# A change to a kernel

A Trainium2 kernel in raw Bass. Each change is traced through the code before it is run; then its result is given, and at the end why.

## The inputs

From the reference program:

~~~python
kernel_name = 'mk_adaln_d1_jaxref_r4_1d2b17'
_drawn_inputs = setup_inputs
def setup_inputs(seed: int=0):
    np.random.seed(seed)
    _w = jnp.asarray
    def _L0_attn_setup():
        import jax, jax.numpy as jnp
        import numpy as np
        HIDDEN = 1024
        HEAD_DIM = 128
        N_Q_HEADS = 32
        N_KV_HEADS = 8
        SLIDING_WINDOW = 256
        ROPE_THETA = 10000.0
        BATCH, SEQ = (1, 512)
        def _rope(t, pos):
            d = t.shape[-1]
            half = d // 2
            inv_freq = ROPE_THETA ** (-jnp.arange(half, dtype=jnp.float32) / half)
            ang = pos[:, None].astype(jnp.float32) * inv_freq[None, :]
            cos = jnp.cos(ang)[None, :, None, :]
            sin = jnp.sin(ang)[None, :, None, :]
            t1, t2 = (t[..., :half], t[..., half:])
            return jnp.concatenate([t1 * cos - t2 * sin, t1 * sin + t2 * cos], axis=-1)
        key = jax.random.key(seed)
        ks = jax.random.split(key, 5)
        w_scale = HIDDEN ** (-0.5)
        return {'x': jax.random.normal(ks[0], (BATCH, SEQ, HIDDEN), jnp.float32), 'wq': jax.random.normal(ks[1], (HIDDEN, N_Q_HEADS * HEAD_DIM), jnp.float32) * w_scale, 'wk': jax.random.normal(ks[2], (HIDDEN, N_KV_HEADS * HEAD_DIM), jnp.float32) * w_scale, 'wv': jax.random.normal(ks[3], (HIDDEN, N_KV_HEADS * HEAD_DIM), jnp.float32) * w_scale, 'wo': jax.random.normal(ks[4], (N_Q_HEADS * HEAD_DIM, HIDDEN), jnp.float32) * w_scale}
    _L0_attn_in = _L0_attn_setup()
    def _L0_ffn_setup():
        import jax, jax.numpy as jnp
        import numpy as np
        N_EXPERTS = 8
        TOP_K = 2
        D_MODEL = 1024
        RANK = 64
        key = jax.random.key(seed)
        k0, k1, k2, k3 = jax.random.split(key, 4)
        inputs = jax.random.normal(k0, (4, 512, D_MODEL), dtype=jnp.float32)
        gate_w = jax.random.normal(k1, (N_EXPERTS, D_MODEL), dtype=jnp.float32) * 0.02
        lora_A = jax.random.normal(k2, (N_EXPERTS, RANK, D_MODEL), dtype=jnp.float32) * 0.02
        lora_B = jax.random.normal(k3, (N_EXPERTS, D_MODEL, RANK), dtype=jnp.float32) * 0.02
        return {'inputs': inputs, 'gate_w': gate_w, 'lora_A': lora_A, 'lora_B': lora_B}
    _L0_ffn_in = _L0_ffn_setup()
    _L0_c = _w((lambda *s: np.random.randn(*s).astype(np.float32) * 0.05)(4, 1024))
    _L0_wmod = _w((lambda *s: np.random.randn(*s).astype(np.float32) * 0.05)(1024, 6 * 1024) * 1024 ** (-0.5))
    _d = {'L0_attn_x': _L0_attn_in['x'], 'L0_attn_wq': _L0_attn_in['wq'], 'L0_attn_wk': _L0_attn_in['wk'], 'L0_attn_wv': _L0_attn_in['wv'], 'L0_attn_wo': _L0_attn_in['wo'], 'L0_ffn_gate_w': _L0_ffn_in['gate_w'], 'L0_ffn_lora_A': _L0_ffn_in['lora_A'], 'L0_ffn_lora_B': _L0_ffn_in['lora_B'], 'L0_c': _L0_c, 'L0_wmod': _L0_wmod}
    _x0 = _d['L0_attn_x']
    _d['L0_attn_x'] = jax.random.normal(jax.random.fold_in(jax.random.key(seed), 1), (4, 512, 1024), dtype=_x0.dtype)
    del _x0
    return _d
def setup_inputs(seed=0):
    import zlib
    import numpy as np
    out = dict(_drawn_inputs(seed))
    spreads = {}
    factors = {'L0_ffn_gate_w': 3.524, 'L0_ffn_lora_A': 3.049, 'L0_ffn_lora_B': 3.055}
    for name, (base, spread) in spreads.items():
        noise = np.random.default_rng([zlib.crc32(name.encode()), seed]).standard_normal(out[name].shape)
        drawn = base * np.exp(spread * noise) if base else spread * noise
        out[name] = jnp.asarray(drawn.astype(out[name].dtype))
    for name, factor in factors.items():
        out[name] = (out[name] * factor).astype(out[name].dtype)
    return out
~~~

## The kernel

This version passes the check below. Parts that the changes do not touch are left out, as marked.

~~~python
from contextlib import ExitStack
import numpy as np
import concourse.bass as bass
from concourse import mybir
F32 = mybir.dt.float32
F32R = mybir.dt.float32r
U32 = mybir.dt.uint32
ALU = mybir.AluOpType
ACT = mybir.ActivationFunctionType
P = 128
BATCH, SEQ, D = 4, 512, 1024
HEADS, KV = 32, 8
# ... lines 13 to 20 left out
E, R = 8, 64
ET = E * R // P
TILES = BATCH * QT
# ... lines 24 to 37 left out
    half = HD // 2
# ... lines 39 to 52 left out
def adaln_block(nc, x, wq, wk, wv, wo, gate_wT, lora_aT, lora_bT, c, wmod, cos, sin, mask, ident, iota, out):
# ... lines 54 to 62 left out
    with ExitStack() as top:
        def sb(stack, name, shape, dt=F32):
            return stack.enter_context(nc.sbuf_tensor(name, shape, dt))
        def sem(name):
            return top.enter_context(nc.semaphore(name))
        bank = [top.enter_context(nc.psum_tensor(f"bank{i}", [P, 512], F32)) for i in range(8)]
# ... lines 69 to 144 left out
        def dve_late_gate(eng, q, row, mabs, msgn):
# ... lines 146 to 148 left out
            eng.tensor_scalar(mabs, raw, -1.0, None, ALU.mult).then_inc(s_gt, 1)
            eng.tensor_scalar(msgn, raw, 0.0, 2.0, ALU.is_ge, ALU.mult).then_inc(s_gt, 1)
            eng.wait_ge(s_gt, v + 2)
            eng.tensor_tensor(mabs, mabs, raw, ALU.max).then_inc(s_gt, 1)
            eng.tensor_scalar(msgn, msgn, -1.0, None, ALU.add).then_inc(s_gt, 1)
# ... lines 154 to 156 left out
            eng.tensor_tensor(row, msgn, mabs, ALU.mult).then_inc(s_gs, 1)
        def dve_late_columns(eng, q):
# ... lines 159 to 161 left out
            for j in range(4):
                dst = modT[1][:, :, s, 2 * j:2 * j + 2].rearrange("p b c -> p c b")
                eng.tensor_scalar(dst, src[:, j, :, 0:BATCH], float(s), None, ALU.add).then_inc(s_mod1, 1)
        def p0_dve(eng):
# ... lines 166 to 169 left out
            eng.tensor_scalar(c_sig[:], c_sig[:], 1.0, None, ALU.add).then_inc(s_sil, 1)
# ... lines 171 to 173 left out
            eng.tensor_tensor(c_in[:], c_in[:], c_sig[:], ALU.mult).then_inc(s_sil, 1)
# ... lines 175 to 180 left out
            for s in range(2):
                for j in range(2):
                    dst = modT[0][:, :, s, 4 * j:4 * j + 4].rearrange("p b c -> p c b")
                    eng.tensor_scalar(dst, src[:, 2 * s + j, :, 0:BATCH], float(s), None, ALU.add).then_inc(s_mod0, 1)
# ... lines 185 to 214 left out
        def pe_late_turn(eng, q, row):
            eng.wait_ge(s_mr1, q - 1)
            for cc in range(2):
                m = eng.transpose(bank[6][:, cc * P:(cc + 1) * P], row[:, cc * P:(cc + 1) * P], ident_t[:])
            m.then_inc(s_mt1, 1)
        def p0_pe(eng):
# ... lines 221 to 234 left out
            for cc in range(4):
                m = eng.transpose(bank[1][:, cc * P:(cc + 1) * P], swapped[0][:, cc * P:(cc + 1) * P], ident_t[:])
# ... lines 237 to 241 left out
            for k in range(KT):
# ... lines 243 to 247 left out
                mk = mm3(eng, bank[0][:], sl(w_k, lambda t: t[:, k, :]), sl(hT, lambda t: t[:, k, :]), k == 0, k == KT - 1)
                if k == KT - 1:
                    mk.then_inc(s_proj, 1)
                mq = mm3(eng, bank[1][:], sl(w_q, lambda t: t[:, k, 0:HD]), sl(hT, lambda t: t[:, k, :]), k == 0, k == KT - 1)
# ... lines 252 to 254 left out
            for h in range(1, GQ):
# ... lines 256 to 258 left out
                pe_project(eng, 0, f"Q{h}", w_q, slice(h * HD, (h + 1) * HD), 1 - h % 2, {}, gate)
            pe_v(eng, 0, False)
        p1 = ExitStack()
        def sl(pair, f):
            return tuple(f(t) for t in pair)
        def split_pair(stack, name, shape):
            return sb(stack, name + "_hi", shape, F32R), sb(stack, name + "_lo", shape, F32R)
# ... lines 266 to 374 left out
        def sp_tile_store(eng, b, t):
            eng.wait_ge(s_llo, b * QT + t + 2)
            for z, tile in enumerate((l_hi, l_lo)):
                eng.dma_start(hT_d[z][bass.ds((b + 1) * P, P), :, t * P:(t + 1) * P], tile[:].bitcast(F32)).then_inc(s_hst, 16)
        def sp_direct_group(eng, n, before_o=None):
# ... lines 380 to 386 left out
        def sp_fetch_ko(eng, n, before_o=None):
# ... lines 388 to 407 left out
        def lora_chunk(c):
            kind, j = ("a", c) if c < 4 else ("b", c - 4)
            raw = lora_aT if kind == "a" else lora_bT
            cols = slice(j * 1024, (j + 1) * 1024)
# ... lines 412 to 444 left out
        def sp_split_group(eng, n, before_q=lambda: None, before_last=lambda: None):
# ... lines 446 to 489 left out
        def chunk(j):
            slot = (1 + j) % 2
            if j == 4:
                dst = sl(w_v, lambda w: w[:])
            elif j < 4:
                dst = sl(w_q, lambda w: w[:, 2 * j:2 * j + 2, :])
            elif j == 5:
                dst = sl(w_k, lambda w: w[:])
            else:
                dst = sl(w_o, lambda w: w[:, j - 6, :])
            src = stage[slot][:]
            if len(dst[0].shape) == 3:
                src = src.rearrange("p (k n) -> p k n", n=dst[0].shape[2])
# ... lines 503 to 553 left out
        def mm3(eng, o, st, mv_, start, stop):
            eng.matmul(o, st[0], mv_[0], start=start, stop=False)
            eng.matmul(o, st[0], mv_[1], start=False, stop=False)
            return eng.matmul(o, st[1], mv_[0], start=False, stop=stop)
        def pe_project(eng, n, name, w, cols, bk, waits, between=lambda k: None):
            bank_free(eng, n, name)
            for k in range(KT):
                if k in waits:
                    eng.wait_ge(*waits[k])
                m = mm3(eng, bank[bk][:], sl(w, lambda t: t[:, k, cols]), sl(hT, lambda t: t[:, k, :]), k == 0, k == KT - 1)
# ... lines 564 to 575 left out
        def pe_wo(eng, n, half, direct):
# ... lines 577 to 588 left out
            for h in range(GQ):
                m = mm3(eng, wo_bank(half)[:], sl(qo, lambda q: q[:, h, t * P:(t + 1) * P]),
                        sl(w_o, lambda w: w[:, h, c * 512:(c + 1) * 512]), h == 0, h == GQ - 1)
            m.then_inc(s_wo, 1)
        OBANK = bank[7]
        def pe_scores(eng, n, u):
# ... lines 595 to 601 left out
            if i == 0:
                q_hi, q_lo = sl(qo, lambda q: q[:, h, 0:P])
# ... lines 604 to 607 left out
            mm3(eng, SBANK[u % 3][:, 0:cols], sl(qo, lambda q: q[:, h, i * P:(i + 1) * P]),
                sl(kt_, lambda k: k[:, kts[0] * P:kts[0] * P + cols]), True, True).then_inc(s_S, 1)
# ... lines 610 to 616 left out
        def pe_values(eng, n, i):
# ... lines 618 to 623 left out
            for b, kt in enumerate(kts):
                m = mm3(eng, OBANK[:], sl(v_, lambda v: v[:, kt, :]), sl(pT[i % 2], lambda p: p[:, b, :]), b == 0, b == len(kts) - 1)
# ... lines 626 to 629 left out
        def pe_attention(eng, n, k_at, k_direct, b1=None, o_direct=True):
            for u in range(UNITS):
# ... lines 632 to 641 left out
                if u in k_at:
# ... lines 643 to 650 left out
                    m = mm3(eng, bank[0][:], sl(w_k, lambda t: t[:, k, :]), sl(hT, lambda t: t[:, k, :]), k == 0, k == KT - 1)
# ... lines 652 to 664 left out
        def pe_qv(eng, n, direct, tile=None, part=None):
            for h in range(GQ):
# ... lines 667 to 676 left out
                pe_project(eng, n, f"Q{h}", w_q, slice(h * HD, (h + 1) * HD), 1 - h % 2, waits, between)
# ... lines 678 to 695 left out
        def pe_v_chunk(eng, k):
            return mm3(eng, bank[1][:], sl(w_v, lambda t: t[:, k, :]), sl(hT, lambda t: t[:, k, :]), k == 0, k == KT - 1)
        def pe_ln_chunk(eng, b1, k, bk, depth=2):
# ... lines 699 to 719 left out
        def pe_groups(eng, b, ln, direct=True):
# ... lines 721 to 744 left out
        def act_rope(eng, n, r, split, between=lambda: None):
# ... lines 746 to 773 left out
        def act_project_split(eng, n, tile=None):
# ... lines 775 to 795 left out
        def act_project(eng, n, batch_done=None, tile=None, part=None, pair=None):
# ... lines 797 to 832 left out
        def act_attention(eng, n, b, more=True, tail=lambda: None, late_v=True):
# ... lines 834 to 922 left out
        def dve_rope(eng, n, r, split=False):
# ... lines 924 to 932 left out
            eng.tensor_tensor(rotated[slot][:], bk[:], cos_t[:], ALU.mult).then_inc(s_dve, 1)
            eng.tensor_tensor(swapped[slot][:], swapped[slot][:], sin_t[:], ALU.mult).then_inc(s_rs, 1)
            eng.wait_ge(s_rs, 5 * n + r + 1)
            eng.wait_ge(s_dve, 5 * n + r + 1)
            eng.tensor_tensor(rotated[slot][:], rotated[slot][:], swapped[slot][:], ALU.add).then_inc(s_ra, 1)
# ... lines 938 to 951 left out
        def dve_wo(eng, n, half):
            t, cc = divmod(half, 2)
            eng.wait_ge(s_wo, 8 * n + half + 2)
            a = acc[:, t, cc * 512:(cc + 1) * 512]
            eng.tensor_tensor(a, wo_bank(half)[:], a, ALU.add).then_inc(s_wor, 1)
# ... lines 957 to 961 left out
        def dve_mask(eng, n, u):
# ... lines 963 to 966 left out
            add = mask_t[:, 3 * P - w:3 * P]
            if u < GQ:
                add = prob[:, u, 0:P]
                eng.tensor_tensor(add, SBANK[u % 3][:, P:2 * P], mask_t[:, 2 * P:3 * P], ALU.add).then_inc(s_m0, 1)
                eng.wait_ge(s_m0, GQ * n + u + 1)
            plain(eng.tensor_tensor_reduce(prob[:, u % GQ, 0:w], SBANK[u % 3][:, 0:w], add, -SCALE, FAR,
                                     ALU.add, ALU.min, nbias[:, u:u + 1])).then_inc(s_msk, 1)
# ... lines 974 to 976 left out
        def dve_normalise(eng, n, u):
            eng.wait_ge(s_rl, UNITS * n + u + 1)
            tile = prob[:, u % GQ, 0:P * len(key_tiles(u // GQ))]
            plain(eng.tensor_scalar(tile, tile, rrow[:, u:u + 1], None, ALU.mult)).then_inc(s_nrm[u % GQ], 1)
        WO_SUM = (12, 14, 16)
        def dve_attention(eng, n, b, last=False, late_v=True):
# ... lines 983 to 1012 left out
        def ln_ops(eng, xt, st, mv_, lv, steps, base, semaphore, ntile, wait_x, wait_sq, fill):
# ... lines 1014 to 1027 left out
            do(eng.tensor_scalar(lv[:, 0, :], mv_[:, :, 1], EPS, None, ALU.add))
            wait_sq()
            do(eng.reciprocal(lv[:, 1, :], lv[:, 1, :])); after()
            do(eng.tensor_tensor(lv[:, 2, :], lv[:, 1, :], lv[:, 1, :], ALU.mult)); after()
            do(eng.tensor_tensor(lv[:, 2, :], lv[:, 2, :], lv[:, 0, :], ALU.mult)); after()
            do(eng.tensor_scalar(lv[:, 2, :], lv[:, 2, :], -0.5, 1.5, ALU.mult, ALU.add)); after()
            do(eng.tensor_tensor(lv[:, 3, :], lv[:, 2, :], lv[:, 1, :], ALU.mult)); after()
            do(eng.tensor_scalar(lv[:, 4, :], mv_[:, :, 0], -1.0, None, ALU.mult)); after()
            do(eng.tensor_tensor(lv[:, 5, :], lv[:, 4, :], lv[:, 3, :], ALU.mult)); after()
# ... lines 1037 to 1042 left out
        def dve_ln_normalise(eng, b1):
            for t in range(QT):
                eng.tensor_scalar(xb[:, t, :], xb[:, t, :], lnv[:, 3, t:t + 1], lnv[:, 5, t:t + 1], ALU.mult, ALU.add).then_inc(s_xn, 1)
# ... lines 1046 to 1048 left out
        def dve_tile(eng, i, between):
# ... lines 1050 to 1052 left out
            eng.tensor_scalar(lx[:], lx[:], lnv[:, 3, 0:1], lnv[:, 5, 0:1], ALU.mult, ALU.add).then_inc(s_lxn, 1)
# ... lines 1054 to 1089 left out
        def dve_group(eng, n, b, part=None, split=False):
# ... lines 1091 to 1093 left out
                dve_wo(eng, n - 1, half)
            for r in range(1, 1 + GQ):
                if part in (2, 3) and r == GQ:
                    dve_late_columns(eng, part)
                dve_rope(eng, n, r, split)
                if part == 1 and r == 3:
                    dve_late_gate(eng, 1, part_row, part_abs, part_sgn)
        def dve_groups(eng, b, ln, split=False):
            with eng.Fori(1, 1 + QT) as g:
                n = b * KV + g
                dve_attention(eng, n - 1, b, late_v=not split)
                dve_rope(eng, n, 0)
                dve_wo(eng, n - 1, 4)
                dve_wo(eng, n - 1, 5)
                if ln:
                    i = b * QT + g - 1
                    def between():
                        dve_wo(eng, n - 1, 6)
                        eng.wait_ge(s_lsq, i + 1)
                    dve_tile(eng, i, between)
                else:
                    dve_tile2(eng, g)
                    dve_wo(eng, n - 1, 6)
                dve_wo(eng, n - 1, 7)
                for r in range(1, 1 + GQ):
                    if ln and r == 3:
                        dve_tile_lo(eng, i)
                    dve_rope(eng, n, r, split)
                    if not ln and r in (2, 3):
                        dve_lora_lo(eng, g, r - 2)
            if ln:
                with eng.Fori(1 + QT, KV) as g:
                    dve_group(eng, b * KV + g, b, split=split)
            else:
                for g in range(1 + QT, KV):
                    dve_group(eng, b * KV + g, b, g - QT)
            dve_attention(eng, b * KV + (KV - 1), b, not ln, not split)
        def dve_residual(eng, b, t, xloads, at=None):
            at = t if at is None else at
            if at == 0:
                eng.wait_ge(s_ga, 16 * b + 16)
            eng.wait_ge(s_wor, 8 * (KV * (b + 1) - 1) + 2 * t + 3)
            eng.tensor_tensor(acc[:, t, :], acc[:, t, :], ga_t[:], ALU.mult).then_inc(s_fin, 1)
            eng.wait_ge(s_fin, 2 * QT * b + 2 * at + 1)
            eng.wait_ge(s_xb[t], 16 * xloads)
            eng.tensor_tensor(xb[:, t, :], xb[:, t, :], acc[:, t, :], ALU.add).then_inc(s_fin, 1)
        p2 = ExitStack()
        bT_hi = sb(p2, "bT_hi", [P, ET, D], F32R)
        x1s = [None, sb(p2, "x1s1", [P, QT, D])]
        us = [sb(p2, f"us{i}", [P, E, R]) for i in range(2)]
        usT = [split_pair(p2, f"usT{i}", [P, ET, P]) for i in range(3)]
        h2_lo = [None] * 4 + [sb(p2, f"h2_lo{k}", [P, SEQ], F32R) for k in range(4, KT)]
        sb(p2, "spare", [P, P])
        aT_hi = sb(p2, "aT_hi", [P, KT, E * R], F32R)
        aT_lo = sb(p2, "aT_lo", [P, KT, E * R], F32R)
        bT_lo = sb(p2, "bT_lo", [P, ET, D], F32R)
        x1s[0] = sb(p2, "x1s0", [P, QT, D])
        xn = sb(p2, "xn", [P, QT, D])
        yo = [sb(p2, f"yo{i}", [P, D]) for i in range(2)]
        gb = [sb(p2, f"gb{i}", [P, D]) for i in range(2)]
        h2_hi = [sb(p2, f"h2_hi{k}", [P, SEQ], F32R) for k in range(KT)]
        h2_lo[0:4] = [sb(p2, f"h2_lo{k}", [P, SEQ], F32R) for k in range(4)]
        with ExitStack() as a:
            g_raw = sb(a, "g_raw", [P, KT, E])
        lgT = sb(p2, "lgT", [2 * E, SEQ])
        gT = sb(p2, "gT", [P, KT, 2 * E], F32R)
        iota_t = sb(p2, "iota_t", [P, 2, E])
        logit = sb(p2, "logit", [P, QT, E])
        top8 = sb(p2, "top8", [P, QT, E])
        idx8 = sb(p2, "idx8", [P, QT, E], U32)
        idxf = sb(p2, "idxf", [P, QT, 2])
        gv = sb(p2, "gv", [P, 5, QT])
        oneh = sb(p2, "oneh", [P, 2, QT, E])
        wfull = sb(p2, "wfull", [P, QT, E])
        p2.close()
        u_a = sem("u_a"); u_b = sem("u_b"); u_g = sem("u_g"); u_x = [sem("u_x0"), sem("u_x1")]; u_gb = [sem("u_gb0"), sem("u_gb1")]
        u_gh = sem("u_gh"); u_gl = sem("u_gl")
        u_ln = sem("u_ln"); u_sq = sem("u_sq"); u_xn = sem("u_xn"); u_lnT = sem("u_lnT"); u_aff = sem("u_aff"); u_lnh = sem("u_lnh"); u_h2 = sem("u_h2")
        u_G = sem("u_G"); u_lg = sem("u_lg"); u_GT = sem("u_GT"); u_gate = sem("u_gate"); u_e = sem("u_e")
        u_U = sem("u_U"); u_us = sem("u_us"); u_TU = sem("u_TU"); u_uh = sem("u_uh"); u_ul = sem("u_ul")
# ... lines 1174 to 1179 stand in the diff
        def sp_x1(eng, t):
            if t == BATCH - 1:
                eng.wait_ge(s_x3, 16 * QT)
            else:
                eng.wait_ge(s_x1, 16 * QT * (t + 1) + 16)
            eng.dma_start(x1s[t % 2][:], x1_d[t * SEQ:(t + 1) * SEQ, :].rearrange("(i p) d -> p i d", p=P)).then_inc(u_x[t % 2], 16)
        def sp_gb(eng, t):
            eng.dma_start(gb[t % 2][:], mod_d[5 * BATCH + t:5 * BATCH + t + 1, :].broadcast_to([P, D])).then_inc(u_gb[t % 2], 16)
        def sp_lora_b(eng, z, dst):
            eng.dma_start(dst[:].bitcast(F32).rearrange("p k n -> p (k n)"), lora_d["b"][z]).then_inc(u_b, 16)
        def p2_sp(eng):
            eng.wait_ge(s_proj, 6 * GROUPS + 1)
            eng.wait_ge(s_dk, 32 * (GROUPS - KV))
            sp_x1(eng, 0)
            eng.wait_ge(s_rst, 64 * QT)
            for z, dst in enumerate((aT_hi, aT_lo)):
                eng.dma_start(dst[:].bitcast(F32).rearrange("p k n -> p (k n)"), lora_d["a"][z]).then_inc(u_a, 16)
            sp_lora_b(eng, 1, bT_lo)
            eng.wait_ge(s_pv, QT * GROUPS)
            eng.dma_start(g_raw[:], gate_wT).then_inc(u_g, 16)
            eng.dma_start(iota_t[:], iota).then_inc(u_g, 16)
            for t in LAST_ORDER:
                eng.dma_start(xb[:, t, :], x_rows[(BATCH - 1) * SEQ + t * P:(BATCH - 1) * SEQ + (t + 1) * P, :]).then_inc(s_xb[t], 16)
            eng.dma_start(ga_t[:], mod_d[3 * BATCH - 1:3 * BATCH, :].broadcast_to([P, D])).then_inc(s_ga, 16)
            eng.wait_ge(s_wo, 8 * GROUPS + 1)
            sp_x1(eng, 1)
            sp_lora_b(eng, 0, bT_hi)
            eng.wait_ge(s_md[1], 64)
            for at, t in enumerate(LAST_ORDER):
                eng.wait_ge(s_fin, 2 * QT * (BATCH - 1) + 2 * at + 2)
                eng.dma_start(x1_d[(BATCH - 1) * SEQ + t * P:(BATCH - 1) * SEQ + (t + 1) * P, :], xb[:, t, :]).then_inc(s_x3, 16)
                if t >= 2:
                    sp_gb(eng, t - 2)
            for t in range(BATCH):
                for i in range(QT):
                    g = t * QT + i
                    rows = out_rows[g * P:(g + 1) * P, :]
                    if g < TILES - 1:
# ... lines 1218 to 1232 stand in the diff
            eng.activation(lnv2[:, 1, cols], lnv2[:, 0, cols], ACT.Sqrt).then_inc(u_sq, 1)
        def act_normalise2(eng, t, tiles=range(QT)):
            eng.wait_ge(u_x[t % 2], 16 * (t // 2 + 1))
            eng.wait_ge(u_ln, CHAIN * (t + 1))
            if t:
                eng.wait_ge(u_lnT, KT * t)
            for i in tiles:
                g = t * QT + i
                eng.activation(xn[:, i, :], x1s[t % 2][:, i, :], ACT.Identity, bias=lnv2[:, 5, g:g + 1], scale=lnv2[:, 3, g:g + 1]).then_inc(u_xn, 1)
        def act_last(eng, s):
            if s == 9:
                act_sqrt2(eng, 0)
            if 12 <= s < 12 + QT:
                act_normalise2(eng, 0, (s - 12,))
        def act_ln2_chunk(eng, t, k):
            v = KT * t + k
            eng.wait_ge(u_lnT, v + 1)
            if v >= 2:
                eng.wait_ge(u_h2, v - 1)
            eng.activation(hf[k % 2][:], bank[6 + k % 2][:], ACT.Identity, bias=modT[1][:, t, 0, k:k + 1],
                           scale=modT[1][:, t, 1, k:k + 1]).then_inc(u_aff, 1)
            eng.wait_ge(u_aff, v + 1)
            eng.activation(h2_hi[k][:], hf[k % 2][:], ACT.Copy).then_inc(u_lnh, 1)
        def act_u(eng, t, i):
            g = t * QT + i
            eng.wait_ge(u_TU, g + 1)
            if g >= 3:
                eng.wait_ge(u_Y, 2 * (g - 2))
            eng.activation(usT[g % 3][0][:], bank[5][:].rearrange("p (c q) -> p c q", q=P), ACT.Copy).then_inc(u_uh, 1)
        def p2_act(eng):
            for k in range(KT):
                act_ln2_chunk(eng, 0, k)
                if k == 3:
                    eng.wait_ge(u_g, 32)
                    eng.activation(gT[:, :, 0:E], g_raw[:], ACT.Copy).then_inc(u_gh, 1)
            for t in range(BATCH):
                eng.wait_ge(u_G, t + 1)
                eng.activation(lgT[:], bank[4][0:2 * E, :], ACT.Copy).then_inc(u_lg, 1)
                eng.wait_ge(u_gate, GATE * t + QT + 2)
                eng.activation(gv[:, 1, :], gv[:, 0, :], ACT.Exp).then_inc(u_e, 1)
                more = t + 1 < BATCH
                if more:
                    act_sqrt2(eng, t + 1)
                act_u(eng, t, 0)
                if more:
                    act_normalise2(eng, t + 1)
                act_u(eng, t, 1)
                for k in range(KT):
                    if more:
                        act_ln2_chunk(eng, t + 1, k)
                    if k in (0, 2):
                        act_u(eng, t, 2 + k // 2)
        def p2_pool(eng):
            eng.wait_ge(u_gh, 1)
            eng.tensor_tensor(gT[:, :, E:2 * E], g_raw[:], gT[:, :, 0:E].bitcast(F32), ALU.subtract).then_inc(u_gl, 1)
            for g in range(TILES - 1):
                t, i = divmod(g, QT)
                for half in range(2):
                    cs = slice(half * 512, (half + 1) * 512)
                    eng.wait_ge(u_y, 2 * g + half + 1)
                    plain(eng.tensor_tensor(yo[i % 2][:, cs], yo[i % 2][:, cs], x1s[t % 2][:, i, cs], ALU.add)).then_inc(u_ya, 1)
        def dve_stats2(eng, t, src, dst, base):
            eng.wait_ge(s_st2, base)
            plain(eng.bn_stats(st2[:, t, 0, :], src[:, 0:512])).then_inc(s_st2, 1)
            eng.bn_stats(st2[:, t, 1, :], src[:, 512:1024]).then_inc(s_st2, 1)
            eng.wait_ge(s_st2, base + 2)
            plain(eng.bn_aggr(dst, st2[:, t, :, :].rearrange("p a s -> p (a s)"))).then_inc(s_st2, 1)
        def dve_chain2(eng, r, part):
            cols = slice(QT * r, QT * (r + 1))
            m = mv2[:].rearrange("p b t s -> p (b t) s")[:, cols, :]
            lv = [lnv2[:, i, cols] for i in range(6)]
            base = CHAIN * r
            if part == 0:
                eng.wait_ge(s_st2, STATS2 + 3 * QT * r)
                eng.tensor_scalar(lv[0], m[:, :, 1], EPS, None, ALU.add).then_inc(u_ln, 1)
                return
            eng.wait_ge(u_sq, r + 1)
            eng.reciprocal(lv[1], lv[1]).then_inc(u_ln, 1)
            eng.wait_ge(u_ln, base + 2)
            eng.tensor_tensor(lv[2], lv[1], lv[1], ALU.mult).then_inc(u_ln, 1)
            eng.wait_ge(u_ln, base + 3)
            eng.tensor_tensor(lv[2], lv[2], lv[0], ALU.mult).then_inc(u_ln, 1)
            eng.wait_ge(u_ln, base + 4)
            eng.tensor_scalar(lv[2], lv[2], -0.5, 1.5, ALU.mult, ALU.add).then_inc(u_ln, 1)
            eng.wait_ge(u_ln, base + 5)
            eng.tensor_tensor(lv[3], lv[2], lv[1], ALU.mult).then_inc(u_ln, 1)
            eng.tensor_scalar(lv[4], m[:, :, 0], -1.0, None, ALU.mult).then_inc(u_ln, 1)
            eng.wait_ge(u_ln, base + 7)
            eng.tensor_tensor(lv[5], lv[4], lv[3], ALU.mult).then_inc(u_ln, 1)
        def dve_last(eng, s):
            if s == 9:
                dve_chain2(eng, 0, 0)
            if s == 11:
                dve_chain2(eng, 0, 1)
        def dve_h2(eng, t, k):
            eng.wait_ge(u_lnh, KT * t + k + 1)
            eng.tensor_tensor(h2_lo[k][:], hf[k % 2][:], h2_hi[k][:].bitcast(F32), ALU.subtract).then_inc(u_h2, 1)
        def dve_gate(eng, t):
            base = GATE * t
            cnt = [0]
            def do(ins):
                cnt[0] += 1
                ins.then_inc(u_gate, 1)
            def after():
                eng.wait_ge(u_gate, base + cnt[0])
            eng.wait_ge(u_GT, t + 1)
            if t:
                eng.wait_ge(u_us, QT * t)
            do(eng.tensor_copy(logit[:].rearrange("p i e -> p (i e)"), bank[4][:, 0:QT * E])); after()
            for i in range(QT):
                do(plain(eng.max(top8[:, i, :], logit[:, i, :])))
            after()
            do(eng.tensor_tensor(gv[:, 0, :], top8[:, :, 1], top8[:, :, 0], ALU.subtract))
            for i in range(QT):
                do(plain(eng.max_index(idx8[:, i, :], top8[:, i, :], logit[:, i, :])))
            assert cnt[0] == 2 * QT + 2
            after()
            do(eng.tensor_copy(idxf[:], idx8[:, :, 0:2])); after()
            spread = iota_t[:, 0, :].unsqueeze(1).broadcast_to([P, QT, E])
            for z in range(2):
                do(eng.tensor_tensor(oneh[:, z, :, :], spread, idxf[:, :, z:z + 1].broadcast_to([P, QT, E]), ALU.is_equal))
            eng.wait_ge(u_e, t + 1)
            do(eng.tensor_scalar(gv[:, 2, :], gv[:, 1, :], 1.0, None, ALU.add)); after()
            do(eng.reciprocal(gv[:, 3, :], gv[:, 2, :])); after()
            do(eng.tensor_tensor(gv[:, 4, :], gv[:, 3, :], gv[:, 1, :], ALU.mult)); after()
            for z in range(2):
                do(eng.tensor_tensor(oneh[:, z, :, :], oneh[:, z, :, :], gv[:, 3 + z, :].unsqueeze(2).broadcast_to([P, QT, E]), ALU.mult))
            after()
            do(eng.tensor_tensor(wfull[:], oneh[:, 0, :, :], oneh[:, 1, :, :], ALU.add)); after()
            assert cnt[0] == GATE, cnt
        def dve_us(eng, t, i):
            g = t * QT + i
            eng.wait_ge(u_U, g + 1)
            if g >= 2:
                eng.wait_ge(u_TU, g - 1)
            eng.tensor_tensor(us[i % 2][:], bank[2 + i % 2][:].rearrange("p (e r) -> p e r", r=R),
                              wfull[:, i, :].unsqueeze(2).broadcast_to([P, E, R]), ALU.mult).then_inc(u_us, 1)
        def dve_u(eng, t, i):
            g = t * QT + i
            eng.wait_ge(u_uh, g + 1)
            eng.tensor_tensor(usT[g % 3][1][:], bank[5][:].rearrange("p (c q) -> p c q", q=P), usT[g % 3][0][:].bitcast(F32),
                              ALU.subtract).then_inc(u_ul, 1)
        def dve_y(eng, t, i, half):
            g = t * QT + i
            cs = slice(half * 512, (half + 1) * 512)
            eng.wait_ge(u_gb[t % 2], 16 * (t // 2 + 1))
# ... lines 1379 to 1389 stand in the diff
            dve_h2(eng, 0, 0)
            for half in range(FILL, 8):
                dve_wo(eng, LAST, half)
                for k in BESIDE_WO[half]:
                    dve_h2(eng, 0, k)
            res(0)
            for t in range(BATCH):
                dve_gate(eng, t)
                dve_us(eng, t, 0)
                if t == 0:
                    res(1)
                t1 = t + 1
                if t1 < BATCH:
                    eng.wait_ge(u_x[t1 % 2], 16 * (t1 // 2 + 1))
                    for i in range(QT):
                        dve_stats2(eng, i, x1s[t1 % 2][:, i, :], mv2[:, t1, i, :], STATS2 + 3 * QT * t + 3 * i)
                        if i == 1:
                            dve_us(eng, t, 1)
                    for part in range(2):
                        dve_chain2(eng, t1, part)
                else:
                    dve_us(eng, t, 1)
                dve_us(eng, t, 2)
                dve_u(eng, t, 0)
                if t == 0:
                    res(2)
                dve_us(eng, t, 3)
                dve_u(eng, t, 1)
                if t == 0:
                    res(3)
                for k in range(KT):
                    if t + 1 < BATCH:
                        dve_h2(eng, t + 1, k)
                    dve_y(eng, t, k // 2, k % 2)
                    if k in (0, 2):
                        dve_u(eng, t, 2 + k // 2)
        def pe_ln2_chunk(eng, t, k):
            v = KT * t + k
            if k == 0:
                eng.wait_ge(u_xn, QT * (t + 1))
                if t == 0:
                    eng.wait_ge(s_ptl, UNITS * GROUPS)
            if v == 1:
                eng.wait_ge(s_ol, QT * GROUPS)
            if v >= 2:
                eng.wait_ge(u_aff, v - 1)
            for i in range(QT):
                m = eng.transpose(bank[6 + k % 2][:, i * P:(i + 1) * P], xn[:, i, k * P:(k + 1) * P], ident_t[:])
            m.then_inc(u_lnT, 1)
        def pe_gate(eng, t, q):
            eng.wait_ge(u_h2, KT * t + 4 * q + 4)
            if q == 0:
                if t:
                    eng.wait_ge(u_us, QT * t)
                else:
                    eng.wait_ge(s_wor, 8 * LAST + 7)
                    eng.wait_ge(u_gl, 1)
            for k in range(4 * q, 4 * q + 4):
                eng.matmul(bank[4][0:2 * E, :], gT[:, k, :], h2_hi[k][:], start=k == 0, stop=False)
                m = eng.matmul(bank[4][0:2 * E, :], gT[:, k, :], h2_lo[k][:], start=False, stop=k == KT - 1)
            if q == 1:
                m.then_inc(u_G, 1)
        def pe_up(eng, t, i):
            g = t * QT + i
            if g >= 2:
                eng.wait_ge(u_us, g - 1)
            else:
                eng.wait_ge(s_wor, 8 * LAST + 8 + i)
                eng.wait_ge(u_a, 32)
            ts = slice(i * P, (i + 1) * P)
            for k in range(KT):
                if i == 0 and k == 3:
                    eng.wait_ge(u_lg, t + 1)
                    for j in range(QT):
                        m = eng.matmul(bank[4][:, j * E:(j + 1) * E], lgT[:, j * P:(j + 1) * P], iota_t[0:2 * E, 1, :], start=True, stop=True)
                    m.then_inc(u_GT, 1)
                m = mm3(eng, bank[2 + i % 2][:], (h2_hi[k][:, ts], h2_lo[k][:, ts]), (aT_hi[:, k, :], aT_lo[:, k, :]), k == 0, k == KT - 1)
            m.then_inc(u_U, 1)
        def pe_turn_u(eng, t, i):
            g = t * QT + i
            eng.wait_ge(u_us, g + 1)
            if g:
                eng.wait_ge(u_ul, g)
            for cc in range(ET):
                m = eng.transpose(bank[5][:, cc * P:(cc + 1) * P], us[i % 2][:, 2 * cc:2 * cc + 2, :].rearrange("p e r -> p (e r)"), ident_t[:])
            m.then_inc(u_TU, 1)
        def pe_down(eng, t, i, half):
            g = t * QT + i
            if g == 0:
                eng.wait_ge(u_b, 32)
            if half == 0:
# ... lines 1481 to 1490 stand in the diff
                pe_wo(eng, LAST, half, True)
                for k in BESIDE_WO[half]:
                    pe_ln2_chunk(eng, 0, k)
            for t in range(BATCH):
                for q in range(2):
                    pe_gate(eng, t, q)
                pe_up(eng, t, 0)
                pe_up(eng, t, 1)
                pe_up(eng, t, 2)
                pe_turn_u(eng, t, 0)
                pe_up(eng, t, 3)
                pe_turn_u(eng, t, 1)
                for k in range(KT):
                    if t + 1 < BATCH:
                        pe_ln2_chunk(eng, t + 1, k)
                    pe_down(eng, t, k // 2, k % 2)
                    if k in (0, 2):
                        pe_turn_u(eng, t, 2 + k // 2)
        block = top.enter_context(nc.Block())
        @block.sync
        def _(eng):
            p0_sp(eng)
            p1_sp(eng)
            p2_sp(eng)
        @block.gpsimd
        def _(eng):
            eng.sem_inc(s_split, 1)
            eng.sem_inc(s_llo, 1)
            p1_pool(eng)
            p2_pool(eng)
        @block.scalar
        def _(eng):
            eng.sem_inc(s_x1, 16)
            eng.sem_inc(s_laf, 1)
            act_load_x(eng, 0, range(QT))
            p0_act(eng)
            p1_act(eng)
            p2_act(eng)
        @block.vector
        def _(eng):
            eng.sem_inc(s_v, 1)
            eng.sem_inc(s_wor, 1)
            eng.sem_inc(s_st2, 1)
            p0_dve(eng)
            p1_dve(eng)
            p2_dve(eng)
        @block.tensor
        def _(eng):
            eng.sem_inc(s_proj, 1)
            eng.sem_inc(s_wo, 1)
            p0_pe(eng)
            p1_pe(eng)
            p2_pe(eng)
_INS = {"L0_attn_x": "x", "L0_attn_wq": "wq", "L0_attn_wk": "wk", "L0_attn_wv": "wv", "L0_attn_wo": "wo",
        "L0_ffn_gate_w": "gate_wT", "L0_ffn_lora_A": "lora_aT", "L0_ffn_lora_B": "lora_bT", "L0_c": "c", "L0_wmod": "wmod"}
def turned(name, a):
    if name in ("wq", "wk", "wv"):
        return np.ascontiguousarray(a.reshape(KT, P, KV, -1).transpose(2, 1, 0, 3).reshape(KV * P, -1))
    if name == "gate_wT":
        return np.ascontiguousarray(a.T.reshape(KT, P, E).transpose(1, 0, 2))
    if name == "lora_aT":
        return np.ascontiguousarray(a.reshape(E * R, D).T.reshape(KT, P, E * R).transpose(1, 0, 2))
    if name == "lora_bT":
        return np.ascontiguousarray(a.transpose(0, 2, 1).reshape(ET, P, D).transpose(1, 0, 2))
    return np.ascontiguousarray(a)
def kernel(**inputs):
    from concourse import bacc
    from concourse.bass_utils import run_bass_kernel_spmd
    nc = bacc.Bacc("TRN2", target_bir_lowering=False, num_devices=1)
    arrays, args = {}, {}
    given = {_INS[k]: turned(_INS[k], np.asarray(v)) for k, v in inputs.items()} | constants()
    for name, a in given.items():
        arrays[f"in_{name}"] = a
        args[name] = nc.dram_tensor(f"in_{name}", a.shape, mybir.dt.from_np(a.dtype), kind="ExternalInput").ap()
    args["out"] = nc.dram_tensor("out", (BATCH, SEQ, D), F32, kind="ExternalOutput").ap()
    adaln_block(nc, **args)
    r = run_bass_kernel_spmd(nc, [arrays], core_ids=[0])
    return r.results[0]["out"]
~~~

## The check

Each version is built for the chip and then run in the instruction-level simulator with its race detector on. The run must end, and the outputs must be finite and agree with the reference within bounds. A version can fail by a data race, a semaphore race, a deadlock, NaN or inf, wrong values, a read of memory that it has not written, or a refusal by the build. The simulator fills memory that was never written with NaN and refuses most reads of bytes that still belong to an earlier tile.

## Change 1, to the kernel above

~~~diff
--- before.py
+++ after.py
@@ -1174,6 +1174,7 @@
         u_Y = sem("u_Y"); u_y = sem("u_y"); u_ya = sem("u_ya"); u_yl = sem("u_yl"); u_out = [sem("u_out0"), sem("u_out1")]; s_x3 = sem("s_x3")
         LAST = GROUPS - 1
         LAST_ORDER = (0, 2, 1, 3)
+        LAST_PIECES = [slice(0, 512), slice(512, 768), slice(768, 1024)]
         BESIDE_WO = {4: (1, 2), 5: (3, 4), 6: (5, 6), 7: (7,)}
         CHAIN = 8
         GATE = 2 * QT + 11
@@ -1218,15 +1219,14 @@
                         eng.wait_ge(u_ya, 2 * g + 2)
                         eng.dma_start(rows, yo[i % 2][:]).then_inc(u_out[i % 2], 16)
                     else:
-                        for half in range(2):
-                            cs = slice(half * 512, (half + 1) * 512)
-                            eng.wait_ge(u_yl, half + 1)
+                        for piece, cs in enumerate(LAST_PIECES):
+                            eng.wait_ge(u_yl, piece + 1)
                             eng.dma_start(rows[:, cs], yo[i % 2][:, cs]).then_inc(u_out[i % 2], 16)
                 if t + 2 < BATCH:
                     sp_x1(eng, t + 2)
                     sp_gb(eng, t + 2)
             eng.wait_ge(u_out[0], 16 * (TILES // 2))
-            eng.wait_ge(u_out[1], 16 * (TILES // 2 + 1))
+            eng.wait_ge(u_out[1], 16 * (TILES // 2 + 2))
         def act_sqrt2(eng, t):
             cols = slice(QT * t, QT * (t + 1))
             eng.wait_ge(u_ln, CHAIN * t + 1)
@@ -1379,11 +1379,17 @@
             eng.wait_ge(u_Y, 2 * g + half + 1)
             if g >= 2:
                 eng.wait_ge(u_out[i % 2], 16 * (g // 2))
+            if g == TILES - 1:
+                for piece in ((0,), (1, 2))[half]:
+                    cs = LAST_PIECES[piece]
+                    y = yo[i % 2][:, cs]
+                    eng.wait_ge(u_Y, 2 * g + piece + 1)
+                    eng.tensor_tensor(y, bank[half][:, cs.start % 512:cs.start % 512 + y.shape[1]], gb[t % 2][:, cs], ALU.mult).then_inc(u_y, 1)
+                    eng.wait_ge(u_y, 2 * g + piece + 1)
+                    eng.tensor_tensor(y, y, x1s[t % 2][:, i, cs], ALU.add).then_inc(u_yl, 1)
+                return
             y = yo[i % 2][:, cs]
             eng.tensor_tensor(y, bank[half][:], gb[t % 2][:, cs], ALU.mult).then_inc(u_y, 1)
-            if g == TILES - 1:
-                eng.wait_ge(u_y, 2 * g + half + 1)
-                eng.tensor_tensor(y, y, x1s[t % 2][:, i, cs], ALU.add).then_inc(u_yl, 1)
         def p2_dve(eng):
             def res(at):
                 dve_residual(eng, BATCH - 1, LAST_ORDER[at], BATCH + 1, at)
@@ -1481,10 +1487,12 @@
                 eng.wait_ge(u_ul, g + 1)
             if g:
                 eng.wait_ge(u_y, 2 * (g - 1) + half + 1)
-            ds_ = slice(half * 512, (half + 1) * 512)
-            for cc in range(ET):
-                m = mm3(eng, bank[half][:], sl(usT[g % 3], lambda u: u[:, cc, :]), (bT_hi[:, cc, ds_], bT_lo[:, cc, ds_]), cc == 0, cc == ET - 1)
-            m.then_inc(u_Y, 1)
+            pieces = LAST_PIECES[1:] if g == TILES - 1 and half == 1 else [slice(half * 512, (half + 1) * 512)]
+            for ds_ in pieces:
+                to = bank[half][:, ds_.start % 512:ds_.start % 512 + ds_.stop - ds_.start]
+                for cc in range(ET):
+                    m = mm3(eng, to, sl(usT[g % 3], lambda u: u[:, cc, :]), (bT_hi[:, cc, ds_], bT_lo[:, cc, ds_]), cc == 0, cc == ET - 1)
+                m.then_inc(u_Y, 1)
         def p2_pe(eng):
             pe_ln2_chunk(eng, 0, 0)
             for half in range(FILL, 8):
~~~

### Trace

1. Hunks in order.
 - Hunk 1 adds `LAST_PIECES`: columns 0:512, 512:768, 768:1024.
 - Hunk 2, on SP: the last tile is stored in three DMAs that wait on `u_yl` 1, 2, 3. The closing wait on `u_out[1]` becomes `16 * (TILES // 2 + 2)`.
 - Hunk 3, on VectorE: `dve_y` for g == TILES - 1 handles one piece at half 0 and two at half 1. It touches `bank[0]`, `bank[1]`, `yo[1]`, `gb[1]`, `x1s[1]`, `u_Y`, `u_y` and `u_yl`.
 - Hunk 4, on TensorE: `pe_down` for g == 15, half 1 runs two accumulation groups into `bank[1]`, each ending with a `u_Y` increment.

2. Sizes. `TILES = BATCH * QT`, and 512 rows over P = 128 give QT = 4, so TILES = 16 and the last tile is g = 15, t = 3, i = 3. Does each piece have matching shapes? Piece 0 uses `bank[0][:, 0:512]` with `yo[1][:, 0:512]`. Piece 1 has cs.start % 512 = 0 and width 256, giving `bank[1][:, 0:256]`. Piece 2 has 768 % 512 = 256, giving `bank[1][:, 256:512]`. On the TensorE side `to` evaluates to the same ranges, with `bT_hi[:, cc, 512:768]` and then `768:1024`. Shapes and columns agree, and no output crosses a bank.

3. `u_Y` values. Tiles 0 to 14 give 2 each, so 30 before the last. At g = 15, half 0 gives 31, half 1 piece 1 gives 32, and piece 2 gives 33. VectorE waits `2 * g + piece + 1` = 31, 32, 33. The outer `eng.wait_ge(u_Y, 2 * g + half + 1)` asks 31, then 32, which is no stronger than the inner one. ScalarE's `act_u` wait is at most 2 * 13 = 26. No count is missed.

4. `u_y` values. After g = 14 the count is 30. The last tile raises it to 31, 32, 33, and the wait after each multiply asks exactly that value, so the add on `y` is ordered behind the multiply on the same engine. GpSimd stops at g = 14 with a wait for 30. TensorE at g = 15 asks `2 * 14 + half + 1`, which is 29 and 30. All of these increments come from VectorE in order. `u_yl` goes to 1, 2, 3 and SP asks 1, 2, 3 in the same order.

5. Output semaphore. Odd tiles 1 to 13 are seven DMAs on `u_out[1]`, making 112. The last tile adds three, making 160. The closing wait is 16 * (8 + 2) = 160. VectorE's reuse wait for `yo[1]` at g = 15 is `16 * (15 // 2)` = 112, which needs all seven earlier stores; the three new stores cannot start before `u_yl`, which comes after it. No partial count can stand in for an unfinished DMA. The even side is 128 from eight stores, unchanged.

6. Do the stores collide with later pieces in `yo[1]`? While SP reads columns 0:512, VectorE writes 512:768; while SP reads 512:768, VectorE writes 768:1024. The ranges are disjoint. Each 256-column row is 1024 bytes, above the 512-byte size for DMA line rate.

7. Operand legality. Each multiply has one PSUM input and one SBUF input with fp32 output to SBUF. Each add has two SBUF inputs that both start at partition 0, so the quadrant hang does not apply. `gb[1]` for t = 3 is covered by the wait for 32 on `u_gb[1]`. `x1s[1]` was waited on through `u_x[1]` for the statistics of t = 3. `LAST_PIECES` is assigned before any of the closures is called.

8. Accumulation flags. Piece 2 begins with `cc == 0`, so `start=True` into `bank[1]`. The Trainium skill's PSUM page says such a matmul clears the written bits of the whole 2 KiB bank in the written quadrants, not the data. Piece 1's group ended at `cc == ET - 1` before that, and nothing accumulates into it again. Its values in columns 0:256 stay, so the arithmetic is right.

9. Who touches `bank[1]` once `u_Y` reaches 32? In the old code half 1 was one group over the whole bank, and the increment on its last matmul released VectorE only after TensorE had finished with the bank. Now TensorE runs ET = 512 / 128 = 4 chunks of three matmuls for piece 1, increments `u_Y` to 32, and goes straight into twelve matmuls writing `bank[1][:, 256:512]`. The loop `for ds_ in pieces` has no wait between the two groups.

10. What does VectorE do at 32? It issues `eng.tensor_tensor(y, bank[half][:, cs.start % 512:...], gb..., ALU.mult)`, reading `bank[1][:, 0:256]` on all partitions. It does not wait for 33. The bytes are disjoint from TensorE's, but the bank and the quadrants are the same. The PSUM page says that a TensorE write with a VectorE read in one bank and quadrant raises `PSUM_COLLISION`, also at disjoint columns, and that ordering must go by bank. No semaphore orders piece 2's matmuls against this read in either direction.

11. Could timing keep them apart? Half 0's multiply and add on VectorE cover 512 fp32 columns each at the 1x rate, roughly 0.7 µs apiece, starting when `u_Y` reaches 31. TensorE starts piece 1 at about that moment, with 12 matmuls of 256 columns at about 110 ns each if warm, about 1.3 µs. Piece 2 needs a similar span after that. VectorE therefore reaches the read at about 1.4 µs, near the start of piece 2, and the overlap is likely. The float32r rate is an estimate, but a slower one lengthens both pieces, and the read still waits only for `u_Y` 32, the end of piece 1.

12. Does the first piece have the same trouble? Piece 0 reads `bank[0]` while TensorE writes `bank[1]`, which are different banks. Piece 2 is read at 33, after the last matmul. Only the piece 1 multiply is exposed.

13. Weighing. Counts, shapes, flags and DMA totals close. What remains is the VectorE read of `bank[1]` columns 0:256 against TensorE's writes of columns 256:512, unordered in the same bank. The values would be right if only bytes were compared, so passing depends on the detector ignoring banks. The forecast is a PSUM bank conflict on the last tile.

Verdict before the run: it fails with a data race (chance of passing: 24 in 100).

### Result

The version failed with a data race.

~~~text
PsumBankConflict: PSUM bank conflict (core 0): DVE READ(bank1) and the earlier PE WRITE(bank1) both use PSUM bank 1, partitions 0-31, and nothing orders them: the earlier instruction is PE instruction #12581 and engine DVE is only synchronized with PE instructions through #12569.
Prior Instruction I-17335 :  PE Matmult out=[dt.float32@bank1_set+256:[[512, 128], [1, 256]]] in=[dt.float32r@bT_hi_set+3840:[[4096, 128], [1, 256]], dt.float32r@usT0_lo_set+384:[[512, 128], [1, 128]]] start_tensor_calc=False stop_tensor_calc=True tile_size=(128, 128) tile_position=(0, 0)  update:S[u_Y]++1
Current Instruction I-9167 : DVE TensorTensor wait:S[u_Y]>=32 out=[dt.float32@yo1_set+512:[[1024, 128], [1, 256]]] in=[dt.float32@bank1_set:[[512, 128], [1, 256]], dt.float32@gb1_set+512:[[1024, 128], [1, 256]]] op=AluOpType.mult  update:S[u_y]++1
~~~

## Trying a fix

Steps 9 and 10 found this: PE instruction #12581 is a piece 2 matmul writing bank 1 from column 256, while the DVE multiply released by `u_Y` >= 32 reads columns 0:256. Piece 2 needs another bank; `bank[6]` is idle by then.

~~~diff
--- before.py
+++ after.py
@@ -1385,5 +1385,5 @@
                     y = yo[i % 2][:, cs]
                     eng.wait_ge(u_Y, 2 * g + piece + 1)
-                    eng.tensor_tensor(y, bank[half][:, cs.start % 512:cs.start % 512 + y.shape[1]], gb[t % 2][:, cs], ALU.mult).then_inc(u_y, 1)
+                    eng.tensor_tensor(y, bank[(0, 1, 6)[piece]][:, cs.start % 512:cs.start % 512 + y.shape[1]], gb[t % 2][:, cs], ALU.mult).then_inc(u_y, 1)
                     eng.wait_ge(u_y, 2 * g + piece + 1)
                     eng.tensor_tensor(y, y, x1s[t % 2][:, i, cs], ALU.add).then_inc(u_yl, 1)
@@ -1490,5 +1490,5 @@
             pieces = LAST_PIECES[1:] if g == TILES - 1 and half == 1 else [slice(half * 512, (half + 1) * 512)]
             for ds_ in pieces:
-                to = bank[half][:, ds_.start % 512:ds_.start % 512 + ds_.stop - ds_.start]
+                to = bank[6 if ds_.start == 768 else half][:, ds_.start % 512:ds_.start % 512 + ds_.stop - ds_.start]
                 for cc in range(ET):
                     m = mm3(eng, to, sl(usT[g % 3], lambda u: u[:, cc, :]), (bT_hi[:, cc, ds_], bT_lo[:, cc, ds_]), cc == 0, cc == ET - 1)
~~~

Piece 2 is written and read in `bank[6]`, so nothing shares bank 1 with the piece 1 multiply. The new risk is the bank's last ScalarE read, chunk 6 of t = 3. `pe_gate` waits for `u_h2` 32, which follows that read through `u_aff` and `u_lnh`, and no later `pe_ln2_chunk` runs. Counts and columns stay unchanged. A left-out line is the small remaining risk. Chance of passing: 94 in 100.

The patched version passed the check.

The run confirms that, in the simulator, moving piece 2 to `bank[6]` closes the conflict and that no other fault shows; the patched version was not run on a chip. It cures the fault, adds no wait and keeps all three pieces, at the price of a third bank for the last tile. `bank[7]` would do as well. Holding piece 2 until `u_y` reaches 32 would also order the two accesses without another bank, but piece 2's matmuls could then no longer run beside the piece 1 multiply.

## Why change 1 failed

The rule that decides is the one on the Trainium skill's PSUM page: a TensorE write and a VectorE read are kept apart by bank and quadrant, not by address. Before the change, the only increment of half 1 sat on the last matmul into `bank[1]`, so the read followed every write of that tile.

On a chip, harm needs the two accesses to overlap in time: the page measured error 1004 and wrong read data even at disjoint columns. That overlap was not run here.

The trace in hindsight. The forecast was right, and steps 9 and 10 decided it. Step 11's timing rests on an estimate of the float32r rate; the result needs no overlap, only missing order. Step 13's open doubt, whether the detector counts banks or bytes, is settled: it counts banks. Step 12's finding that piece 0 is safe fits the patched version, which keeps pieces 0 and 1 in `bank[0]` and `bank[1]` and passed.

To carry over. When one PSUM accumulation group is split so that a reader is released after the first part, check which bank the next part writes. Between two engines, disjoint columns of the same bank and quadrant still need to be ordered, for example by a semaphore, or moved to a different bank or quadrant.
